# A change to a kernel

A Trainium2 kernel in raw Bass. Each change is traced through the code before it is run; then its result is given, and at the end why.

## The inputs

From the reference program:

~~~python
kernel_name = 'mk_cond_seq_d2_seqx_r4_d7c5d6'
~~~

The reference program's inputs, by name, type and shape:

~~~text
x: float32 [64, 64, 512]
itok_B_17_1546: int32 [64]
itok_B_1_2: int32 [64]
_lenS: int32 [64]
L0_cond_Wq: float32 [512, 512]
L0_cond_Wk: float32 [512, 512]
L0_cond_Wv: float32 [512, 512]
L0_cond_Wp: float32 [512, 512]
L0_cond_bp: float32 [512]
L0_cond_cW1: float32 [512, 2048]
L0_cond_cb1: float32 [2048]
L0_cond_cW2: float32 [2048, 512]
L0_cond_cb2: float32 [512]
L0_cond_mW1: float32 [1024, 2048]
L0_cond_mb1: float32 [2048]
L0_cond_mW2: float32 [2048, 512]
L0_cond_mb2: float32 [512]
L1_cond_W_down: float32 [3, 512, 256]
L1_cond_b_down: float32 [3, 256]
L1_cond_W_up: float32 [3, 256, 512]
L1_cond_b_up: float32 [3, 512]
L1_cond_gamma: float32 [3, 512]
L1_cond_beta: float32 [3, 512]
~~~

## The kernel

This version passes the check below. Parts that the changes do not touch are left out, as marked.

~~~python
from contextlib import ExitStack
import concourse.bass as bass
from concourse import mybir
P = 128
F32 = mybir.dt.float32
F32R = mybir.dt.float32r
I32 = mybir.dt.int32
ALU = mybir.AluOpType
ACT = mybir.ActivationFunctionType
AX_X = mybir.AxisListType.X
B, S, D = 64, 64, 512
H = 4 * D
R, KD = 3, 256
TOK = 512
NT = B * S // TOK
BT = TOK // S
DC = D // P
JH = H // P
NP = TOK // P
SCALE = float(D) ** -0.5
LN_EPS = 1e-5
W1_STAGE, W1_RING, W2_RING = 4, 8, 2
W1_AHEAD = 4
QT, QA, QC, QM = DC, DC, JH, 2 * JH
Q_PRE = QT + QA + QC
Q_ITER = QT + QM + QA + QC
G_PRE = DC + DC + JH
G_ITER = DC + JH + DC + JH
LATE = B - BT
NG = 2 * R
NPAIR = B // 2 + 2 * ((R - 1) // 2)
NSLOT = 2 * NPAIR
UNROLL = 4
LOOPS = (NPAIR - 3) // UNROLL
CB1, MB1, BP, CB2, MB2 = 0, JH, 2 * JH, 2 * JH + DC, 2 * JH + 2 * DC
NBIAS = 2 * JH + 3 * DC
def program(nc, xT, xk, w1c, w1m, w2c, w2m, wqT, wkT, wvT, wp, bias, target, role,
            wd, wu, bd, bu, gamma, beta, out):
    wa_dram = nc.dram_tensor("wa_blocks", (2 * DC, P, D), F32).ap()
    z_dram = nc.dram_tensor("z_by_batch", (B, P, DC * S), F32).ap()
    ctx = ExitStack()
    with ctx:
        def sb(name, shape, dt=F32, on=ctx):
            return on.enter_context(nc.sbuf_tensor(name, shape, dt))
        def sem(name):
            return ctx.enter_context(nc.semaphore(name))
        def f32(ap):
            return ap.bitcast(F32)
        def hl(name, shape, on=ctx):
            return sb(name + "_hi", shape, F32R, on), sb(name + "_lo", shape, F32R, on)
# ... lines 51 to 69 left out
        t_hi, t_lo = hl("t", [P, DC, TOK], early)
        y_hi, y_lo = hl("y", [P, DC, TOK], early)
# ... lines 72 to 77 left out
            before = sb("before", [B, B], on=tile0)
# ... lines 79 to 90 left out
            rows_f = sb("rows_f", [R, KD + D], on=tile0)
            rows_hi, rows_lo = hl("rows", [R, KD + D], tile0)
# ... lines 93 to 99 left out
        w1_st = sb("w1_st", [P, W1_STAGE, D], on=main)
        w1_hi, w1_lo = hl("w1", [P, W1_RING, D], main)
        a_hi, a_lo = hl("a", [P, DC, TOK], main)
        c_hi, c_lo = hl("c", [P, DC, TOK], main)
# ... lines 104 to 140 left out
        def bank(name):
            return ctx.enter_context(nc.psum_tensor(name, [P, 512], F32))
        hb = [bank("hb0"), bank("hb1")]
        acc = [bank(f"acc{c}") for c in range(DC)]
        sp_bank = bank("scores")
        y_bank = bank("yb")
        def s_parts(bank):
            return bank[:, 0:2 * P].rearrange("p (h n) -> p h n", h=2)
        def pt_part(bank):
            return bank[:, 2 * P:3 * P]
        def y_parts(bank):
            return bank[:].rearrange("p (c h n) -> p c h n", c=2, h=2)
# ... lines 153 to 159 left out
        w1_hi_s, w1_lo_s = sem("w1_hi_split"), sem("w1_lo_split")
# ... lines 161 to 176 left out
        ohb_s, zero_p = sem("onehot_bias"), sem("p_exp_zeroed")
        qk_loaded = [sem(f"wq_wk_loaded{k}") for k in range(DC)]
        wv_loaded, wp_loaded = sem("wv_loaded"), sem("wp_loaded")
        qw_hi, qw_lo = sem("projection_hi"), sem("projection_lo")
        wa_mm, wa_out, wa_stored = sem("product_mm"), sem("product_out"), sem("product_stored")
        sort_in, sort_v, sort_mm, sorted_s = sem("roles_loaded"), sem("sort_vector"), sem("sort_mm"), sem("order_ready")
        l1_loaded, l1_hi, l1_lo = [sem("down_loaded"), sem("up_loaded")], sem("adapter_hi"), sem("adapter_lo")
        rows_loaded = sem("bias_rows_loaded")
        row_hi, row_lo, row_in = sem("bias_row_hi"), sem("bias_row_lo"), sem("bias_row_moved")
        gb_loaded, ones_s, mhalf_s = sem("gamma_beta_loaded"), sem("ones_ready"), sem("minus_half")
        zl = [sem(f"z_loaded{k}") for k in range(4)]
# ... lines 188 to 191 left out
        a_stored = [sem("first_stored0"), sem("first_stored1")]
        b_stored = [sem("second_stored0"), sem("second_stored1")]
        zb_rows = zb[:].rearrange("p b c s -> p (b c s)").rearrange("p (k n) -> p k n", k=DC)
        def bcol(col):
            return bias_sb[:, col:col + 1]
        block = ctx.enter_context(nc.Block())
        @block.sync
        def _(sp):
            for k in range(DC):
                sp.dma_start(xr[:, k, :], wqT[:, k, :]).then_inc(qk_loaded[k], 16)
                sp.dma_start(zb_rows[:, k, :], wkT[:, k, :]).then_inc(qk_loaded[k], 16)
            sp.dma_start(x_st[:], xT[0]).then_inc(x0_loaded, 16)
            sp.dma_start(wv_st[:], wvT).then_inc(wv_loaded, 16)
            sp.dma_start(role_i[:], role).then_inc(sort_in, 16)
            sp.dma_start(bias_sb[:], bias).then_inc(const_in, 16)
            sp.dma_start(tgt_i[:], target.to_broadcast([P, B])).then_inc(const_in, 16)
            sp.wait_ge(qw_lo, 2 * DC)
            sp.dma_start(zb_rows, wp).then_inc(wp_loaded, 16)
            for r in range(R):
                sp.dma_start(f32(brow[0:1, r, :]), f32(rows_hi[r:r + 1, :])).then_inc(row_in, 16)
                sp.dma_start(f32(brow[1:2, r, :]), f32(rows_lo[r:r + 1, :])).then_inc(row_in, 16)
            for k in range(2):
                sp.wait_ge(wa_out, DC * (k + 1))
                sp.dma_start(wa_dram[k * DC:(k + 1) * DC].rearrange("j p n -> p j n"), w1_st[:]).then_inc(wa_stored, 16)
            sp.wait_ge(wa_stored, 32)
            def load_w1(q, k, src, reuse=True):
                if reuse:
                    sp.wait_ge(w1_lo_s, q - (W1_STAGE - 1))
                sp.dma_start(w1_st[:, k % W1_STAGE, :], src).then_inc(w1_loaded[k % W1_STAGE], 16)
            def load_w2(n, k, src, reuse=True):
                if reuse:
                    sp.wait_ge(w2_lo_s, n - (W2_RING - 1))
                sp.dma_start(w2_st[:, k % W2_RING, :], src).then_inc(w2_loaded[k % W2_RING], 16)
            def head(q, n_end, src, w2_last, w2_next):
                for c in range(W1_AHEAD):
                    load_w1(q + c, c, src[c])
                    if w2_last is w2c:
                        load_w2(n_end - 3 + c, JH - 3 + c, w2_last[JH - 3 + c] if c < 3 else w2_next[0])
                    elif c % 2:
                        load_w2(n_end - 1 + c // 2, JH - 1 + c // 2, w2_last[JH - 1] if c == 1 else w2_next[0])
            def body_m(q, n):
                for k in range(W1_AHEAD, QM):
                    load_w1(q + k, k, w1m[k])
                    if k % 2:
                        j = (k - W1_AHEAD) // 2 + 1
                        load_w2(n + j, j, w2m[j])
            def body_c(q, n):
                for k in range(W1_AHEAD, QC):
                    load_w1(q + k, k, w1c[k])
                    load_w2(n + k - 3, k - 3, w2c[k - 3], reuse=not (isinstance(n, int) and k - 3 < W2_RING))
# ... lines 242 to 261 left out
            def load_z(n, slot):
                for k, table in enumerate((first_t, second_t)):
                    b = sp.value_load(table[0:1, bass.ds(n, 1)], min_val=0, max_val=B - 1)
                    sp.dma_start(zs[:, slot, k, :, :].rearrange("p c s -> p (c s)"),
                                 z_dram[bass.ds(b, 1)].rearrange("o p f -> (o p) f")).then_inc(zl[slot], 16)
            def store_second(n, slot):
                b = sp.value_load(second_t[0:1, bass.ds(n, 1)], min_val=0, max_val=B - 1)
                dst = out[bass.ds(b, 1)].rearrange("o s d -> (o s) d")
                sp.wait_ge(yo_s, n + 1)
                sp.wait_ge(a_stored[slot], (n - slot) * 8 + 16)
                sp.dma_start(dst, yo[S:2 * S, slot, :]).then_inc(b_stored[slot], 16)
# ... lines 273 to 276 left out
            for n in range(4):
                load_z(n, n)
            sp.wait_ge(w1_lo_s, q + QM)
            sp.wait_ge(w2_lo_s, n_end)
            sp.dma_start(gam[:], gamma.to_broadcast([P, R, D])).then_inc(gb_loaded, 16)
# ... lines 282 to 285 left out
            def unit(m, u, load):
                if load:
                    sp.wait_ge(zl_s, m + 3)
                    load_z(m + 6, (u + 2) % 4)
                store_second(m, u % 2)
# ... lines 291 to 302 left out
        def _(pool):
            pool.dma_start(rows_f[:, 0:KD], bd).then_inc(rows_loaded, 16)
            pool.dma_start(rows_f[:, KD:KD + D], bu).then_inc(rows_loaded, 16)
            nc.gpsimd.memset(ident[:], 0.0).then_inc(pool_c, 1)
            nc.gpsimd.memset(before[:], 1.0).then_inc(pool_c, 1)
# ... lines 308 to 320 left out
            def load_xk(t, p):
                pool.dma_start(xk_st[:, p % 2, :], xk[bass.ds(t * NP + p, 1)].rearrange("o p d -> (o p) d")
                               ).then_inc(xk_loaded[p % 2], 16)
# ... lines 324 to 330 left out
            with pool.Fori(0, NT - 1) as i:
                for p in range(NP):
                    pool.wait_ge(xk_lo_s, i * NP + (NP + p - 1))
                    load_xk(i + 1, p)
                pool.wait_ge(x_lo_s, i * DC + 2 * DC)
# ... lines 336 to 349 left out
            def inverse_std(n, slot, reuse):
                pool.wait_ge(ve_s, n + 1)
                if reuse:
                    pool.wait_ge(yn_s, n - 1)
                nc.gpsimd.tensor_tensor(rstd[:, slot:slot + 1], veps[:, slot:slot + 1], mhalf[:],
                                        ALU.pow).then_inc(rstd_s, 1)
                pool.wait_ge(rstd_s, n + 1)
                nc.gpsimd.tensor_tensor(nbias[:, slot:slot + 1], negm[:, slot:slot + 1], rstd[:, slot:slot + 1],
                                        ALU.mult).then_inc(nb_s, 1)
            def store_first(n, slot):
                b = pool.value_load(first_t[0:1, bass.ds(n, 1)], min_val=0, max_val=B - 1)
                dst = out[bass.ds(b, 1)].rearrange("o s d -> (o s) d")
                pool.wait_ge(yo_s, n + 1)
                pool.dma_start(dst, yo[0:S, slot, :]).then_inc(a_stored[slot], 16)
            inverse_std(0, 0, False)
            inverse_std(1, 1, False)
            store_first(0, 0)
            with pool.Fori(0, LOOPS) as k:
                for u in range(UNROLL):
                    inverse_std(k * UNROLL + (2 + u), u % 2, True)
                    store_first(k * UNROLL + (1 + u), (1 + u) % 2)
            for n in range(LOOPS * UNROLL + 2, NPAIR):
                inverse_std(n, n % 2, True)
                store_first(n - 1, (n - 1) % 2)
            store_first(NPAIR - 1, (NPAIR - 1) % 2)
            for s in range(2):
                pool.wait_ge(a_stored[s], 16 * ((NPAIR + 1 - s) // 2))
        @block.scalar
        def _(act):
            for k in range(DC):
                act.wait_ge(qk_loaded[k], 32)
                nc.scalar.copy(t_hi[:, k, :], xr[:, k, :]).then_inc(qw_hi, 1)
                nc.scalar.copy(y_hi[:, k, :], zb_rows[:, k, :]).then_inc(qw_hi, 1)
            def split_w1(q, k):
                if isinstance(q, int) and q < 2 * DC:
                    act.wait_ge(wa_out, DC if q < DC else 2 * DC)
                else:
                    act.wait_ge(w1_loaded[k % W1_STAGE], (q - 2 * DC - k % W1_STAGE) * (16 // W1_STAGE) + 16)
                nc.scalar.copy(w1_hi[:, k % W1_RING, :], w1_st[:, k % W1_STAGE, :]).then_inc(w1_hi_s, 1)
            def split_w2(n, k):
                act.wait_ge(w2_loaded[k % W2_RING], (n - k % W2_RING) * (16 // W2_RING) + 16)
                act.wait_ge(acc_mm, n - 1)
                nc.scalar.copy(w2_hi[:, k % W2_RING, :], w2_st[:, k % W2_RING, :]).then_inc(w2_hi_s, 1)
            def split_x(t, c):
                if isinstance(t, int) and t == 0:
                    act.wait_ge(x0_loaded, 16)
                else:
                    act.wait_ge(x_loaded, t * 16)
                nc.scalar.copy(x_hi[:, c, :], x_st[:, c, :]).then_inc(x_hi_s, 1)
            def softmax(m):
                act.wait_ge(nmx_s, m + 1)
                for k in range(2):
                    r = slice(k * S, (k + 1) * S)
                    ins = nc.scalar.activation(pe_[r, r], s_sb[r, :], ACT.Exp, bias=nmx[r, :], scale=SCALE,
                                               accum_out=rs[r, :])
                ins.then_inc(exp_s, 1)
            def split_xk(m, p):
                act.wait_ge(xk_loaded[p % 2], (m - p % 2) * 8 + 16)
                nc.scalar.copy(xk_hi[:], xk_st[:, p % 2, :]).then_inc(xk_hi_s, 1)
            def split_pt(m, bank):
                act.wait_ge(pt_mm, m + 1)
                nc.scalar.copy(pt_hl[:, 0], pt_part(bank)).then_inc(pt_hi_s, 1)
            def split_y(m, p, h):
                act.wait_ge(y_sum, m * 2 + h + 1)
                nc.scalar.copy(y_hi[:, 2 * h:2 * h + 2, p * P:(p + 1) * P], y_sb[:, 2 * h:2 * h + 2]).then_inc(y_hi_s, 1)
            def attention(m, s):
                p = s // 4
                if s % 4 == 0:
                    softmax(m + p)
                if s % 4 == 1:
                    split_pt(m + p, sp_bank)
                    split_xk(m + p, p)
                if s % 4 == 2:
                    split_y(m + p, p, 0)
                    split_y(m + p, p, 1)
            def stage_a(g, q, pos):
                for c in range(DC):
                    act.wait_ge(h_mm, g + c + 1)
                    nc.scalar.activation(a_hi[:, c, :], hb[c % 2][:], ACT.Identity,
                                         bias=bcol(BP + c)).then_inc(h_hi_s, 1)
                    split_w1(q + c + W1_AHEAD, pos + c + W1_AHEAD)
            def gelu(g, j, col):
                act.wait_ge(h_mm, g + j + 1)
                act.wait_ge(h_lo_s, g + j - 1)
                nc.scalar.activation(h_hi[:, j % 2, :], hb[j % 2][:], ACT.Gelu, bias=bcol(col + j))
                nc.scalar.activation(hf[:, j % 2, :], hb[j % 2][:], ACT.Gelu,
                                     bias=bcol(col + j)).then_inc(h_hi_s, 1)
            def stage_c(g, q, pos, n, x_next):
                for j in range(JH):
                    split_w1(q + j + W1_AHEAD, pos + j + W1_AHEAD)
                    gelu(g, j, CB1)
                    split_w2(n + j + 1, j + 1)
                    if 4 <= j < 4 + DC:
                        split_x(x_next, j - 4)
# ... lines 444 to 456 left out
                            split_z(j - (JH - 2), j - (JH - 2))
            def split_l1(j):
                for load, w, j0 in ((0, wd_hi, 4), (1, wu_hi, 10)):
                    if j0 <= j < j0 + R:
                        act.wait_ge(l1_loaded[load], 16)
                        nc.scalar.copy(w[:, j - j0].rearrange("p k n -> p (k n)"), l1_st[:, j - j0, :]).then_inc(l1_hi, 1)
            def split_z(n, slot):
                if isinstance(n, int) and n < 2:
                    act.wait_ge(l1_lo, 2 * R)
                act.wait_ge(zl[slot], (n - slot) * 8 + 32)
                nc.scalar.copy(z_hi[:, slot].rearrange("p c (k s) -> p c k s", k=2),
                               zs[:, slot].rearrange("p k c s -> p c k s")).then_inc(zh_s, 1)
            def cms_hi(t):
                for c in range(DC):
                    act.wait_ge(cf_s, t * DC + c + 1)
                    nc.scalar.copy(c_hi[:, c, :], cf[:, c, :]).then_inc(c_hi_s, 1)
            for c in range(DC):
                split_x(0, c)
            for k in range(DC):
                split_w1(k, k)
            act.wait_ge(wv_loaded, 16)
            for c in range(DC):
                act.wait_ge(h_mm, c + 1)
                nc.scalar.copy(t_hi[:, c, :], hb[c % 2][:]).then_inc(h_hi_s, 1)
                if c == 0:
                    act.wait_ge(wp_loaded, 16)
                nc.scalar.copy(a_hi[:, c, :], wv_st[:, c, :]).then_inc(qw_hi, 1)
                nc.scalar.copy(c_hi[:, c, :], zb_rows[:, c, :]).then_inc(qw_hi, 1)
            act.wait_ge(zero_p, 1)
            softmax(0)
            for p in range(NP):
                split_pt(p, s_banks0[p % 2])
                split_xk(p, p)
                if p + 1 < NP:
                    softmax(p + 1)
                else:
                    for k in range(2):
                        split_w1(DC + k, DC + k)
                split_y(p, p, 0)
                split_y(p, p, 1)
            for k in range(2, DC):
                split_w1(DC + k, DC + k)
            stage_a(DC, QT, QT)
            act.wait_ge(row_in, 2 * R * 16)
            act.wait_ge(w2_loaded[0], 16)
            nc.scalar.copy(w2_hi[:, 0, :], w2_st[:, 0, :]).then_inc(w2_hi_s, 1)
            for j in range(JH):
                split_w1(QT + QA + j + W1_AHEAD, j + W1_AHEAD)
                gelu(2 * DC, j, CB1)
                if j == 0:
                    act.wait_ge(w2_loaded[1], 16)
                    nc.scalar.copy(w2_hi[:, 1, :], w2_st[:, 1, :]).then_inc(w2_hi_s, 1)
                else:
                    split_w2(j + 1, j + 1)
                if 4 <= j < 4 + DC:
                    split_x(1, j - 4)
            with act.Fori(0, NT - 1) as i:
                g = i * G_ITER + G_PRE
                q = i * Q_ITER + Q_PRE
                n = i * (2 * JH) + JH
                for c in range(DC):
                    for e in ((), (0, 1), (2,), (3,))[c]:
                        act.wait_ge(cf_s, i * DC + e + 1)
                        nc.scalar.copy(c_hi[:, e, :], cf[:, e, :]).then_inc(c_hi_s, 1)
                    act.wait_ge(h_mm, g + c + 1)
                    nc.scalar.copy(t_hi[:, c, :], hb[c % 2][:]).then_inc(h_hi_s, 1)
                    split_w1(q + c + W1_AHEAD, c + W1_AHEAD)
                stage_m(g + DC, q + QT, QT, n, i * NP + NP)
# ... lines 525 to 529 left out
            def gelu_pair(n, slot):
                act.wait_ge(d_mm, n + 1)
                nc.scalar.activation(hs[:, slot, :], d_ps[slot][:, 0:KD], ACT.Gelu).then_inc(gelu_s, 1)
            def normalise(n, slot):
                act.wait_ge(nb_s, n + 1)
                nc.scalar.activation(yn[:, slot, :], u_ps[slot][:], ACT.Identity, bias=nbias[:, slot:slot + 1],
                                     scale=rstd[:, slot:slot + 1]).then_inc(yn_s, 1)
            def unit(n, u, z, d, norm):
                act.wait_ge(ht_mm, n + 1)
                nc.scalar.copy(ht_hi[:, u % 2, :], ht_ps[u % 2][:, 0:KD]).then_inc(ht_hi_s, 1)
                early = isinstance(n, int) and n == 1
                if early:
# ... lines 542 to 554 left out
            with act.Fori(0, LOOPS) as k:
                for u in range(UNROLL):
                    unit(k * UNROLL + (2 + u), 2 + u, True, True, True)
            for n in range(LOOPS * UNROLL + 2, NPAIR):
                unit(n, n % 4, n + 3 < NPAIR, n + 1 < NPAIR, True)
            normalise(NPAIR - 1, (NPAIR - 1) % 2)
        @block.vector
        def _(dve):
            nc.vector.memset(pe_[:], 0.0).then_inc(zero_p, 1)
            nc.vector.memset(ones[:], 1.0).then_inc(const_s, 1)
            dve.wait_ge(pool_c, 7)
            nc.vector.tensor_copy(ident_r[:], ident[:]).then_inc(const_s, 1)
            def split_projection(n, lo, hi, src):
                dve.wait_ge(qw_hi, n + 1)
                nc.vector.tensor_tensor(lo, src, f32(hi), ALU.subtract).then_inc(qw_lo, 1)
            nc.vector.memset(ones2f[:], 1.0).then_inc(ones_s, 1)
            dve.wait_ge(ones_s, 1)
            nc.vector.tensor_copy(ones2[:], ones2f[:]).then_inc(ones_s, 1)
            dve.wait_ge(rows_loaded, 32)
            nc.vector.tensor_copy(rows_hi[:], rows_f[:]).then_inc(row_hi, 1)
            dve.wait_ge(row_hi, 1)
            nc.vector.tensor_tensor(rows_lo[:], rows_f[:], f32(rows_hi[:]), ALU.subtract).then_inc(row_lo, 1)
            for k in range(DC):
                split_projection(2 * k, t_lo[:, k, :], t_hi[:, k, :], xr[:, k, :])
                split_projection(2 * k + 1, y_lo[:, k, :], y_hi[:, k, :], zb_rows[:, k, :])
            def product(m):
                dve.wait_ge(wa_mm, m + 1)
                if m == DC:
                    dve.wait_ge(w1_lo_s, DC)
                    dve.wait_ge(wa_stored, 16)
                k = m % DC
                nc.vector.tensor_copy(w1_st[:, :, k * P:(k + 1) * P],
                                      acc[k][:].rearrange("p (j n) -> p j n", j=DC)).then_inc(wa_out, 1)
            def onehot_bias():
                dve.wait_ge(const_in, 32)
                nc.vector.tensor_copy(tgt_f[:], tgt_i[:]).then_inc(const_s, 1)
                dve.wait_ge(const_s, 3)
                for c in range(DC):
                    nc.vector.tensor_scalar(ohb[:, c, :], tgt_f[:], iota_p[:, c:c + 1], bcol(CB2 + c),
                                            ALU.is_equal, ALU.add).then_inc(ohb_s, 1)
            did = [0]
            def link(ins):
                did[0] += 1
                ins.then_inc(sort_v, 1)
                dve.wait_ge(sort_v, did[0])
            def sort_groups():
                dve.wait_ge(sort_in, 16)
                link(nc.vector.tensor_copy(role_f[:], role_i[:]))
                link(nc.vector.tensor_scalar(role_f[:], role_f[:], 0.0, float(R - 1), ALU.max, ALU.min))
                link(nc.vector.tensor_copy(batch_f[:, 0:1], iota_p[0:B, 0:1]))
                link(nc.vector.memset(batch_f[:, 1:2], 1.0))
                link(nc.vector.tensor_copy(batch_f[:, 2:3], role_f[:]))
                link(nc.vector.tensor_scalar(group_f[:], batch_f[:, 0:1], float(LATE), float(R), ALU.is_ge, ALU.mult))
                link(nc.vector.tensor_tensor(group_f[:], group_f[:], role_f[:], ALU.add))
                link(nc.vector.tensor_scalar(onehot[:], iota_f[0:B, 0:NG], group_f[:], None, ALU.is_equal))
            def sort_slots():
                dve.wait_ge(sort_mm, 2)
                for r in range(NG):
# ... lines 613 to 621 left out
                link(nc.vector.tensor_scalar(slot1[:], iota_f[0:B, :], rank[:], None, ALU.is_equal))
            def sort_pairs():
                dve.wait_ge(sort_mm, 3)
                link(nc.vector.tensor_copy(slots[:].rearrange("o v n k -> o (v n k)"), y_bank[0:1, 64:64 + 3 * NSLOT]))
# ... lines 626 to 633 left out
                nc.vector.tensor_copy(second_t[:], pick[:, 2]).then_inc(sorted_s, 1)
            def split_w1(q, k):
                dve.wait_ge(w1_hi_s, q + 1)
                nc.vector.tensor_tensor(w1_lo[:, k % W1_RING, :], w1_st[:, k % W1_STAGE, :],
                                        f32(w1_hi[:, k % W1_RING, :]), ALU.subtract).then_inc(w1_lo_s, 1)
            def split_w2(n, k):
                dve.wait_ge(w2_hi_s, n + 1)
                nc.vector.tensor_tensor(w2_lo[:, k % W2_RING, :], w2_st[:, k % W2_RING, :],
                                        f32(w2_hi[:, k % W2_RING, :]), ALU.subtract).then_inc(w2_lo_s, 1)
            def split_x(t, c):
                dve.wait_ge(x_hi_s, t * DC + c + 1)
                nc.vector.tensor_tensor(x_lo[:, c, :], x_st[:, c, :], f32(x_hi[:, c, :]),
                                        ALU.subtract).then_inc(x_lo_s, 1)
            def row_max(m, bank):
                dve.wait_ge(s_mm, m + 1)
                parts = s_parts(bank).rearrange("p h n -> p n h")
                for k in range(2):
                    r = slice(k * S, (k + 1) * S)
                    ins = nc.vector.reduce_sum(s_sb[r, :], parts[r, r, :], AX_X)
                ins.then_inc(s_sum, 1)
                dve.wait_ge(s_sum, m + 1)
                nc.vector.reduce_max(mx[:], s_sb[:], AX_X).then_inc(mx_s, 1)
                dve.wait_ge(mx_s, m + 1)
                nc.vector.tensor_scalar(nmx[:], mx[:], -SCALE, None, ALU.mult).then_inc(nmx_s, 1)
            def normalise_p(m):
                dve.wait_ge(exp_s, m + 1)
                nc.vector.reciprocal(rinv[:], rs[:]).then_inc(rinv_s, 1)
                dve.wait_ge(rinv_s, m + 1)
                nc.vector.tensor_scalar(pn[:], pe_[:], rinv[:], None, ALU.mult).then_inc(pn_s, 1)
            def split_xk(m, p):
                dve.wait_ge(xk_hi_s, m + 1)
                nc.vector.tensor_tensor(xk_lo[:], xk_st[:, p % 2, :], f32(xk_hi[:]),
                                        ALU.subtract).then_inc(xk_lo_s, 1)
            def split_pt(m, bank):
                dve.wait_ge(pt_hi_s, m + 1)
                nc.vector.tensor_tensor(pt_hl[:, 1], pt_part(bank), f32(pt_hl[:, 0]), ALU.subtract).then_inc(pt_lo_s, 1)
            def sum_y(m, h, bank):
                dve.wait_ge(y_mm, m * 2 + h + 1)
                nc.vector.reduce_sum(y_sb[:, 2 * h:2 * h + 2], y_parts(bank).rearrange("p c h n -> p c n h"),
                                     AX_X).then_inc(y_sum, 1)
            def split_y(m, p, h):
                dve.wait_ge(y_hi_s, m * 2 + h + 1)
                half = (slice(None), slice(2 * h, 2 * h + 2), slice(p * P, (p + 1) * P))
                nc.vector.tensor_tensor(y_lo[half], y_sb[:, 2 * h:2 * h + 2], f32(y_hi[half]),
                                        ALU.subtract).then_inc(y_lo_s, 1)
            def attention(m, s):
                p = s // 4
                if s % 4 == 0:
                    row_max(m + p, sp_bank)
                    normalise_p(m + p)
                if s % 4 == 1:
                    split_pt(m + p, sp_bank)
                    split_xk(m + p, p)
                if s % 4 == 2:
                    split_y(m + p, p, 0)
                    sum_y(m + p, 1, y_bank)
                    split_y(m + p, p, 1)
            def t_lo_half(g, c):
                dve.wait_ge(h_hi_s, g + c + 1)
                nc.vector.tensor_tensor(t_lo[:, c, :], hb[c % 2][:], f32(t_hi[:, c, :]),
                                        ALU.subtract).then_inc(h_lo_s, 1)
            def stage_a(g, q, pos, between=None):
                for c in range(DC):
                    dve.wait_ge(h_hi_s, g + c + 1)
                    nc.vector.scalar_tensor_tensor(out=a_lo[:, c, :], in0=hb[c % 2][:], scalar=bcol(BP + c),
                                                   in1=f32(a_hi[:, c, :]), op0=ALU.add,
                                                   op1=ALU.subtract).then_inc(h_lo_s, 1)
                    split_w1(q + c + W1_AHEAD, pos + c + W1_AHEAD)
                    if between and c:
                        between(c - 1)
                if between:
                    between(DC - 1)
            def h_lo_half(g, j):
                dve.wait_ge(h_hi_s, g + j + 1)
                nc.vector.tensor_tensor(h_lo[:, j % 2, :], hf[:, j % 2, :], f32(h_hi[:, j % 2, :]),
                                        ALU.subtract).then_inc(h_lo_s, 1)
            def stage_c(g, q, pos, n, x_next, more={}):
                for j in range(JH):
                    split_w1(q + j + W1_AHEAD, pos + j + W1_AHEAD)
                    h_lo_half(g, j)
                    split_w2(n + j + 1, j + 1)
                    if 4 <= j < 4 + DC:
                        split_x(x_next, j - 4)
                    if j in more:
                        more[j]()
# ... lines 719 to 736 left out
            def split_l1(j):
                for w_hi, w_lo, j0, at in ((wd_hi, wd_lo, 4, 0), (wu_hi, wu_lo, 10, R)):
                    if j0 <= j < j0 + R:
                        r = j - j0
                        dve.wait_ge(l1_hi, at + r + 1)
                        nc.vector.tensor_tensor(w_lo[:, r].rearrange("p k n -> p (k n)"), l1_st[:, r, :],
                                                f32(w_hi[:, r]).rearrange("p k n -> p (k n)"),
                                                ALU.subtract).then_inc(l1_lo, 1)
            def split_z(n, slot):
                dve.wait_ge(zh_s, n + 1)
                nc.vector.tensor_tensor(z_lo[:, slot].rearrange("p c (k s) -> p c k s", k=2),
                                        zs[:, slot].rearrange("p k c s -> p c k s"),
                                        f32(z_hi[:, slot]).rearrange("p c (k s) -> p c k s", k=2),
                                        ALU.subtract).then_inc(zl_s, 1)
            def batches(ap):
                return ap.rearrange("p (b s) -> p b s", s=S)
            def cms_f32(t, c, n_end):
                if c == 0:
                    dve.wait_ge(acc_mm, n_end)
                oh = ohb[:, c, bass.ds(t * BT, BT)]
                nc.vector.tensor_tensor(batches(cf[:, c, :]), batches(acc[c][:]),
                                        oh.unsqueeze(2).to_broadcast([P, BT, S]),
                                        ALU.add).then_inc(cf_s, 1)
            def add_x(t, c):
                dve.wait_ge(cf_s, t * DC + c + 1)
                dve.wait_ge(xr_loaded, t * 16 + 16)
                nc.vector.tensor_tensor(xr[:, c, :], xr[:, c, :], cf[:, c, :], ALU.add).then_inc(xr_sum, 1)
            def cms_lo(t, c):
                dve.wait_ge(c_hi_s, t * DC + c + 1)
                nc.vector.tensor_tensor(c_lo[:, c, :], cf[:, c, :], f32(c_hi[:, c, :]),
                                        ALU.subtract).then_inc(c_lo_s, 1)
            def z_chunk(t, c, n_end):
                if c == 0:
                    dve.wait_ge(acc_mm, n_end)
                    dve.wait_ge(xr_sum, t * DC + DC)
                nc.vector.scalar_tensor_tensor(out=zt[:, c % 2, :], in0=acc[c][:], scalar=bcol(MB2 + c),
                                               in1=xr[:, c, :], op0=ALU.add, op1=ALU.add).then_inc(zt_s, 1)
                dve.wait_ge(zt_s, t * DC + c + 1)
                nc.vector.tensor_scalar(zb[:, :, c, :], batches(zt[:, c % 2, :]), 0.0, 1.0,
                                        ALU.max, ALU.min).then_inc(z_ready, 1)
            for c in range(DC):
                split_x(0, c)
            for m in range(DC):
                product(m)
            for k in range(DC):
                split_w1(k, k)
            for c in range(DC):
                t_lo_half(0, c)
                split_projection(2 * DC + 2 * c, a_lo[:, c, :], a_hi[:, c, :], wv_st[:, c, :])
                split_projection(2 * DC + 2 * c + 1, c_lo[:, c, :], c_hi[:, c, :], zb_rows[:, c, :])
            row_max(0, s_banks0[0])
            normalise_p(0)
            product(DC)
            for p in range(NP):
                split_pt(p, s_banks0[p % 2])
                split_xk(p, p)
                if p + 1 < NP:
                    row_max(p + 1, s_banks0[(p + 1) % 2])
                    normalise_p(p + 1)
                    product(DC + p + 1)
                else:
                    for k in range(2):
                        split_w1(DC + k, DC + k)
                for h in range(2):
                    sum_y(p, h, y_banks0[h])
                    split_y(p, p, h)
                if p == 1:
                    sort_groups()
            for k in range(2, DC):
                split_w1(DC + k, DC + k)
            stage_a(DC, QT, QT)
            split_w2(0, 0)
            stage_c(2 * DC, QT + QA, 0, 0, 1, {2: onehot_bias, 6: sort_slots, 12: sort_pairs})
            dve.wait_ge(ohb_s, DC)
            with dve.Fori(0, NT - 1) as i:
                g = i * G_ITER + G_PRE
                q = i * Q_ITER + Q_PRE
                n = i * (2 * JH) + JH
                t_lo_half(g, 0)
                split_w1(q + W1_AHEAD, W1_AHEAD)
                cms_f32(i, 0, n)
                cms_f32(i, 1, n)
                cms_lo(i, 0)
                t_lo_half(g, 1)
                split_w1(q + 1 + W1_AHEAD, 1 + W1_AHEAD)
                cms_f32(i, 2, n)
                cms_lo(i, 1)
                t_lo_half(g, 2)
                split_w1(q + 2 + W1_AHEAD, 2 + W1_AHEAD)
                cms_f32(i, 3, n)
                cms_lo(i, 2)
                t_lo_half(g, 3)
                split_w1(q + 3 + W1_AHEAD, 3 + W1_AHEAD)
                cms_lo(i, 3)
                stage_m(g + DC, q + QT, QT, n, i, i * NP + NP)
                qa, ga = q + QT + QM, g + DC + JH
                stage_a(ga, qa, QT + QM, between=lambda c: z_chunk(i, c, n + JH))
                stage_c(ga + DC, qa + QA, 0, n + JH, i + 2)
            g, q, n = (NT - 1) * G_ITER + G_PRE, (NT - 1) * Q_ITER + Q_PRE, (NT - 1) * 2 * JH + JH
# ... lines 836 to 842 left out
            def stats(n, slot):
                dve.wait_ge(u_mm, n + 1)
                nc.vector.bn_stats(st6[:], u_ps[slot][:]).then_inc(st_s, 1)
            def moments(n, slot):
                nc.vector.bn_aggr(mv[:], st6[:]).then_inc(mv_s, 1)
                dve.wait_ge(mv_s, n + 1)
                nc.vector.tensor_scalar(negm[:, slot:slot + 1], mv[:, 0:1], -1.0, None, ALU.mult)
                nc.vector.tensor_scalar(veps[:, slot:slot + 1], mv[:, 1:2], LN_EPS, None, ALU.add).then_inc(ve_s, 1)
# ... lines 851 to 863 left out
            def unit(n, u, z, tail, scale, reuse):
# ... lines 865 to 870 left out
                nc.vector.tensor_tensor(ht_lo[:, u % 2, :], ht_ps[u % 2][:, 0:KD], f32(ht_hi[:, u % 2, :]),
                                        ALU.subtract).then_inc(ht_lo_s, 1)
                if tail:
                    moments(n - 1, (u - 1) % 2)
# ... lines 875 to 893 left out
            stats(NPAIR - 1, (NPAIR - 1) % 2)
            dve.wait_ge(st_s, NPAIR)
            dve.wait_ge(ve_s, NPAIR - 1)
            moments(NPAIR - 1, (NPAIR - 1) % 2)
            for n in (NPAIR - 2, NPAIR - 1):
                scale_shift(n, n % 2, True)
        @block.tensor
        def _(pe):
            def mm3(ps, w, x, first, last):
                nc.tensor.matmul(ps, w[0], x[0], start=first, stop=False)
                nc.tensor.matmul(ps, w[0], x[1], start=False, stop=False)
                return nc.tensor.matmul(ps, w[1], x[0], start=False, stop=last)
            def chunk(pair, k, cols):
                return [half[:, k, cols] for half in pair]
            ALL = slice(0, TOK)
            def w1_block(k, c):
                cols = slice(c * P, (c + 1) * P)
                return w1_hi[:, k % W1_RING, cols], w1_lo[:, k % W1_RING, cols]
            def product(m):
                lhs, rhs = ((t_hi, t_lo), (y_hi, y_lo)) if m < DC else ((a_hi, a_lo), (c_hi, c_lo))
                rows = slice((m % DC) * P, (m % DC + 1) * P)
                if m == DC:
                    pe.wait_ge(wa_out, DC)
                for k in range(DC):
                    if m % DC == 0:
                        pe.wait_ge(qw_lo, m // DC * 2 * DC + 2 * k + 2)
                    ins = mm3(acc[m % DC][:], chunk(lhs, k, rows), chunk(rhs, k, ALL), k == 0, k == DC - 1)
                ins.then_inc(wa_mm, 1)
            def sort_counts():
                pe.wait_ge(sort_v, 8)
                nc.tensor.matmul(y_bank[0:B, 0:NG], before[:], onehot[:], start=True, stop=True).then_inc(sort_mm, 1)
                nc.tensor.matmul(y_bank[0:B, NG:2 * NG], ones[:], onehot[:], start=True, stop=True).then_inc(sort_mm, 1)
            def sort_gather():
                pe.wait_ge(sort_v, 8 + 2 * NG + 1 + (NG - 1) + 4)
                for v in range(3):
                    ins = nc.tensor.matmul(y_bank[0:1, 64 + v * NSLOT:64 + (v + 1) * NSLOT], batch_f[:, v:v + 1],
                                           slot1[:], start=True, stop=True)
                ins.then_inc(sort_mm, 1)
            def project(g, c, w, x, first=None):
                if first is not None:
                    pe.wait_ge(w1_lo_s, first)
                else:
                    pe.wait_ge(h_lo_s, g + c - 1)
                for k in range(DC):
                    ins = mm3(hb[c % 2][:], w1_block(w + c, k), chunk(x, k, ALL), k == 0, k == DC - 1)
                ins.then_inc(h_mm, 1)
            def half_step(pos, bank, kq, x, first, last, ready=None):
                for k in range(DC):
                    if ready is not None and k in (0, DC - 1):
                        pe.wait_ge(h_lo_s, ready - (k == 0))
                    ins = mm3(hb[bank][:], w1_block(pos + kq, k), chunk(x, k, ALL), first and k == 0, last and k == DC - 1)
                if last:
                    ins.then_inc(h_mm, 1)
            def second_layer(g_next, j, free=None):
                pe.wait_ge(h_lo_s, g_next)
                if free is not None:
                    pe.wait_ge(*free)
                for c in range(DC):
                    cols = slice(c * P, (c + 1) * P)
                    ins = mm3(acc[c][:], (w2_hi[:, j % W2_RING, cols], w2_lo[:, j % W2_RING, cols]),
                              (h_hi[:, j % 2, :], h_lo[:, j % 2, :]), j == 0, j == JH - 1)
                ins.then_inc(acc_mm, 1)
            def scores(m, p, bank):
                cols = slice(p * P, (p + 1) * P)
                wide = s_parts(bank)
                rest = wide[:, 1]
                for k in range(DC):
                    if k:
                        nc.tensor.matmul(rest, t_lo[:, k, cols], x_hi[:, k, cols], start=False, stop=False)
                    ins = nc.tensor.matmul(wide, t_hi[:, k, cols], x_hl[:, :, k, cols], start=k == 0,
                                           stop=k == DC - 1)
                    if k == 0:
                        nc.tensor.matmul(rest, t_lo[:, k, cols], x_hi[:, k, cols], start=False, stop=False)
                ins.then_inc(s_mm, 1)
            def turn_p(m, bank):
                pe.wait_ge(pn_s, m + 1)
                nc.tensor.transpose(pt_part(bank), pn[:], ident[:]).then_inc(pt_mm, 1)
            def values(m, h, bank):
                if h == 0:
                    pe.wait_ge(pt_lo_s, m + 1)
                    pe.wait_ge(xk_lo_s, m + 1)
                    if not isinstance(m, int) or m:
                        pe.wait_ge(y_lo_s, m * 2)
                elif bank is y_bank:
                    pe.wait_ge(y_sum, m * 2 + 1)
                wide = y_parts(bank)
                for c in range(2):
                    cols = slice((2 * h + c) * P, (2 * h + c + 1) * P)
                    nc.tensor.matmul(wide[:, c], xk_hi[:, cols], pt_hl[:], start=True, stop=False)
                    ins = nc.tensor.matmul(wide[:, c, 1], xk_lo[:, cols], pt_hl[:, 0], start=False, stop=True)
                ins.then_inc(y_mm, 1)
            def attention(m, s, before_second_layer):
                p = s // 4
                if before_second_layer:
                    if s % 4 == 2:
                        values(m + p, 0, y_bank)
                    return
                if s % 4 == 0:
                    scores(m + p, p, sp_bank)
                if s % 4 == 1:
                    turn_p(m + p, sp_bank)
                if s % 4 == 2:
                    values(m + p, 1, y_bank)
            def stage_c(g, free, more={}):
                for j in range(JH):
                    half_step(0, j % 2, j, (a_hi, a_lo), True, True, g if j == 0 else None)
                    if j:
                        second_layer(g + j, j - 1, free if j == 1 else None)
                    if j in more:
                        more[j]()
            def stage_m(g, pos, t, pair, flush=None):
                pe.wait_ge(h_lo_s, g - 1)
                half_step(pos, 0, 0, (a_hi, a_lo), True, False)
                if flush:
                    flush()
                pe.wait_ge(h_lo_s, g)
                half_step(pos, 1, 2, (a_hi, a_lo), True, False)
                pe.wait_ge(c_lo_s, t * DC + DC)
                half_step(pos, 0, 1, (c_hi, c_lo), False, True)
                if pair is not None:
                    attention(pair, 0, False)
                half_step(pos, 1, 3, (c_hi, c_lo), False, True)
                second_layer(g + 1, 0, (cf_s, t * DC + DC))
                if pair is not None:
                    attention(pair, 1, False)
                for j in range(2, JH):
                    half_step(pos, j % 2, 2 * j, (a_hi, a_lo), True, False)
                    half_step(pos, j % 2, 2 * j + 1, (c_hi, c_lo), False, True)
                    if pair is not None:
                        attention(pair, j, True)
                    second_layer(g + j, j - 1)
                    if pair is not None:
                        attention(pair, j, False)
            for m in range(DC):
                product(m)
            pe.wait_ge(x_lo_s, DC)
            for c in range(DC):
                project(0, c, 0, (x_hi, x_lo), first=c + 1 if c < 2 else None)
            pe.wait_ge(h_lo_s, DC)
            scores(0, 0, s_banks0[0])
            product(DC)
            for p in range(NP):
                turn_p(p, s_banks0[p % 2])
                if p + 1 < NP:
                    scores(p + 1, p + 1, s_banks0[(p + 1) % 2])
                    product(DC + p + 1)
                for h in range(2):
                    values(p, h, y_banks0[h])
            pe.wait_ge(y_lo_s, 2 * NP)
            for c in range(DC):
                project(DC, c, QT, (y_hi, y_lo), first=QT + c + 1 if c < 2 else None)
            stage_c(2 * DC, None, {4: sort_counts, 10: sort_gather})
            with pe.Fori(0, NT - 1) as i:
                g = i * G_ITER + G_PRE
                pe.wait_ge(x_lo_s, i * DC + 2 * DC)
                project(g, 0, 0, (x_hi, x_lo))
                second_layer(g, JH - 1)
                for c in range(1, DC):
                    project(g, c, 0, (x_hi, x_lo))
                stage_m(g + DC, QT, i, i * NP + NP)
                ga = g + DC + JH
                pe.wait_ge(y_lo_s, i * (2 * NP) + 4 * NP)
                project(ga, 0, QT + QM, (y_hi, y_lo))
                second_layer(ga, JH - 1)
                for c in range(1, DC):
                    project(ga, c, QT + QM, (y_hi, y_lo))
                stage_c(ga + DC, (zt_s, i * DC + DC))
            g = (NT - 1) * G_ITER + G_PRE
            stage_m(g, 0, NT - 1, None, flush=lambda: second_layer(g, JH - 1))
# ... lines 1063 to 1066 left out
            def pair_role(n):
                return pe.value_load(role_t[0:1, bass.ds(n, 1)], min_val=0, max_val=R - 1)
            def rows(ap, r):
                return ap[:, bass.ds(r, 1)].rearrange("p o n -> p (o n)")
            def down(n, u):
                r = pair_role(n)
                pe.wait_ge(zl_s, n + 1)
                ps = d_ps[u % 2][:, 0:KD]
                nc.tensor.matmul(ps, ones2[:], rows(brow[:, :, 0:KD], r), start=True, stop=False)
                for k in range(DC):
                    w = [rows(half[:, :, k, :], r) for half in (wd_hi, wd_lo)]
                    ins = mm3(ps, (z_hi[:, u % 4, k, :], z_lo[:, u % 4, k, :]), w, False, k == DC - 1)
                ins.then_inc(d_mm, 1)
            def turn(n, u, reuse):
                r = pair_role(n)
                pe.wait_ge(gelu_s, n + 1)
                for k in range(KD // P):
                    ins = nc.tensor.transpose(ht_ps[u % 2][:, k * P:(k + 1) * P], hs[:, u % 2, k * P:(k + 1) * P],
                                              ident[:])
                ins.then_inc(ht_mm, 1)
                ps = u_ps[u % 2]
                if reuse:
# ... lines 1089 to 1097 left out
            def up(n, u, r):
                pe.wait_ge(ht_lo_s, n + 1)
                for k in range(KD // P):
                    w = [rows(half[:, :, k, :], r) for half in (wu_hi, wu_lo)]
                    cols = slice(k * P, (k + 1) * P)
                    ins = mm3(u_ps[u % 2][:], (ht_hi[:, u % 2, cols], ht_lo[:, u % 2, cols]), w, False,
                              k == KD // P - 1)
                ins.then_inc(u_mm, 1)
            def unit(n, u, d, reuse):
                r = turn(n, u, reuse)
                if d:
                    down(n + 1, u + 1)
                up(n, u, r)
# ... lines 1111 to 1118 left out
def kernel(**inputs):
# ... lines 1120 to 1122 left out
    a = {k.removeprefix("L0_cond_").removeprefix("L1_cond_"): np.asarray(v) for k, v in inputs.items()}
    def rows(w):
        return w.reshape(-1, P, w.shape[-1]).transpose(1, 0, 2)
    def blocks(w):
        k, n = w.shape
        return w.reshape(k // D, DC, P, n // P, P).transpose(3, 0, 2, 1, 4).reshape(-1, P, D)
# ... lines 1129 to 1152 left out
    args = [nc.dram_tensor(n, v.shape, mybir.dt.from_np(v.dtype), kind="ExternalInput").ap() for n, v in arrays.items()]
    out = nc.dram_tensor("out", (B, S, D), F32, kind="ExternalOutput").ap()
# ... lines 1155 to 1158 left out
~~~

## The check

Each version is built for the chip and then run in the instruction-level simulator with its race detector on. The run must end, and the outputs must be finite and agree with the reference within bounds. A version can fail by a data race, a semaphore race, a deadlock, NaN or inf, wrong values, a read of memory that it has not written, or a refusal by the build. The simulator fills memory that was never written with NaN and refuses most reads of bytes that still belong to an earlier tile.

## Change 1, to the kernel above

~~~diff
--- before.py
+++ after.py
@@ -380,6 +380,14 @@
                 act.wait_ge(qk_loaded[k], 32)
                 nc.scalar.copy(t_hi[:, k, :], xr[:, k, :]).then_inc(qw_hi, 1)
                 nc.scalar.copy(y_hi[:, k, :], zb_rows[:, k, :]).then_inc(qw_hi, 1)
+            def product(m):
+                act.wait_ge(wa_mm, m + 1)
+                if m == DC:
+                    act.wait_ge(w1_lo_s, DC)
+                    act.wait_ge(wa_stored, 16)
+                k = m % DC
+                nc.scalar.copy(w1_st[:, :, k * P:(k + 1) * P],
+                               acc[k][:].rearrange("p (j n) -> p j n", j=DC)).then_inc(wa_out, 1)
             def split_w1(q, k):
                 if isinstance(q, int) and q < 2 * DC:
                     act.wait_ge(wa_out, DC if q < DC else 2 * DC)
@@ -472,6 +480,8 @@
                     nc.scalar.copy(c_hi[:, c, :], cf[:, c, :]).then_inc(c_hi_s, 1)
             for c in range(DC):
                 split_x(0, c)
+            for m in (1, 3):
+                product(m)
             for k in range(DC):
                 split_w1(k, k)
             act.wait_ge(wv_loaded, 16)
@@ -487,13 +497,16 @@
             for p in range(NP):
                 split_pt(p, s_banks0[p % 2])
                 split_xk(p, p)
+                if p:
+                    split_y(p - 1, p - 1, 0)
+                    split_y(p - 1, p - 1, 1)
                 if p + 1 < NP:
                     softmax(p + 1)
-                else:
-                    for k in range(2):
-                        split_w1(DC + k, DC + k)
-                split_y(p, p, 0)
-                split_y(p, p, 1)
+                product(DC + p)
+            for k in range(2):
+                split_w1(DC + k, DC + k)
+            split_y(NP - 1, NP - 1, 0)
+            split_y(NP - 1, NP - 1, 1)
             for k in range(2, DC):
                 split_w1(DC + k, DC + k)
             stage_a(DC, QT, QT)
@@ -570,19 +583,11 @@
             nc.vector.memset(ones2f[:], 1.0).then_inc(ones_s, 1)
             dve.wait_ge(ones_s, 1)
             nc.vector.tensor_copy(ones2[:], ones2f[:]).then_inc(ones_s, 1)
-            dve.wait_ge(rows_loaded, 32)
-            nc.vector.tensor_copy(rows_hi[:], rows_f[:]).then_inc(row_hi, 1)
-            dve.wait_ge(row_hi, 1)
-            nc.vector.tensor_tensor(rows_lo[:], rows_f[:], f32(rows_hi[:]), ALU.subtract).then_inc(row_lo, 1)
             for k in range(DC):
                 split_projection(2 * k, t_lo[:, k, :], t_hi[:, k, :], xr[:, k, :])
                 split_projection(2 * k + 1, y_lo[:, k, :], y_hi[:, k, :], zb_rows[:, k, :])
-            def product(m):
-                dve.wait_ge(wa_mm, m + 1)
-                if m == DC:
-                    dve.wait_ge(w1_lo_s, DC)
-                    dve.wait_ge(wa_stored, 16)
-                k = m % DC
+            def product(k):
+                dve.wait_ge(wa_mm, k + 1)
                 nc.vector.tensor_copy(w1_st[:, :, k * P:(k + 1) * P],
                                       acc[k][:].rearrange("p (j n) -> p j n", j=DC)).then_inc(wa_out, 1)
             def onehot_bias():
@@ -776,7 +781,11 @@
                                         ALU.max, ALU.min).then_inc(z_ready, 1)
             for c in range(DC):
                 split_x(0, c)
-            for m in range(DC):
+            dve.wait_ge(rows_loaded, 32)
+            nc.vector.tensor_copy(rows_hi[:], rows_f[:]).then_inc(row_hi, 1)
+            dve.wait_ge(row_hi, 1)
+            nc.vector.tensor_tensor(rows_lo[:], rows_f[:], f32(rows_hi[:]), ALU.subtract).then_inc(row_lo, 1)
+            for m in (0, 2):
                 product(m)
             for k in range(DC):
                 split_w1(k, k)
@@ -786,27 +795,25 @@
                 split_projection(2 * DC + 2 * c + 1, c_lo[:, c, :], c_hi[:, c, :], zb_rows[:, c, :])
             row_max(0, s_banks0[0])
             normalise_p(0)
-            product(DC)
             for p in range(NP):
                 split_pt(p, s_banks0[p % 2])
                 split_xk(p, p)
                 if p + 1 < NP:
                     row_max(p + 1, s_banks0[(p + 1) % 2])
+                if p:
+                    split_y(p - 1, p - 1, 0)
+                    split_y(p - 1, p - 1, 1)
+                if p + 1 < NP:
                     normalise_p(p + 1)
-                    product(DC + p + 1)
-                else:
-                    for k in range(2):
-                        split_w1(DC + k, DC + k)
                 for h in range(2):
                     sum_y(p, h, y_banks0[h])
-                    split_y(p, p, h)
-                if p == 1:
-                    sort_groups()
-            for k in range(2, DC):
+            split_y(NP - 1, NP - 1, 0)
+            split_y(NP - 1, NP - 1, 1)
+            for k in range(DC):
                 split_w1(DC + k, DC + k)
             stage_a(DC, QT, QT)
             split_w2(0, 0)
-            stage_c(2 * DC, QT + QA, 0, 0, 1, {2: onehot_bias, 6: sort_slots, 12: sort_pairs})
+            stage_c(2 * DC, QT + QA, 0, 0, 1, {1: sort_groups, 3: onehot_bias, 6: sort_slots, 12: sort_pairs})
             dve.wait_ge(ohb_s, DC)
             with dve.Fori(0, NT - 1) as i:
                 g = i * G_ITER + G_PRE
@@ -909,16 +916,18 @@
             def w1_block(k, c):
                 cols = slice(c * P, (c + 1) * P)
                 return w1_hi[:, k % W1_RING, cols], w1_lo[:, k % W1_RING, cols]
-            def product(m):
-                lhs, rhs = ((t_hi, t_lo), (y_hi, y_lo)) if m < DC else ((a_hi, a_lo), (c_hi, c_lo))
-                rows = slice((m % DC) * P, (m % DC + 1) * P)
-                if m == DC:
+            def product_rows(m, k, lhs, rhs):
+                rows = slice(m * P, (m + 1) * P)
+                ins = mm3(acc[m][:], chunk(lhs, k, rows), chunk(rhs, k, ALL), k == 0, k == DC - 1)
+                if k == DC - 1:
+                    ins.then_inc(wa_mm, 1)
+            def product2(m):
+                if m == 0:
                     pe.wait_ge(wa_out, DC)
                 for k in range(DC):
-                    if m % DC == 0:
-                        pe.wait_ge(qw_lo, m // DC * 2 * DC + 2 * k + 2)
-                    ins = mm3(acc[m % DC][:], chunk(lhs, k, rows), chunk(rhs, k, ALL), k == 0, k == DC - 1)
-                ins.then_inc(wa_mm, 1)
+                    if m == 0:
+                        pe.wait_ge(qw_lo, 2 * DC + 2 * k + 2)
+                    product_rows(m, k, (a_hi, a_lo), (c_hi, c_lo))
             def sort_counts():
                 pe.wait_ge(sort_v, 8)
                 nc.tensor.matmul(y_bank[0:B, 0:NG], before[:], onehot[:], start=True, stop=True).then_inc(sort_mm, 1)
@@ -1024,19 +1033,21 @@
                     second_layer(g + j, j - 1)
                     if pair is not None:
                         attention(pair, j, False)
-            for m in range(DC):
-                product(m)
+            for k in range(DC):
+                pe.wait_ge(qw_lo, 2 * k + 2)
+                for m in range(DC):
+                    product_rows(m, k, (t_hi, t_lo), (y_hi, y_lo))
             pe.wait_ge(x_lo_s, DC)
             for c in range(DC):
                 project(0, c, 0, (x_hi, x_lo), first=c + 1 if c < 2 else None)
             pe.wait_ge(h_lo_s, DC)
             scores(0, 0, s_banks0[0])
-            product(DC)
+            product2(0)
             for p in range(NP):
                 turn_p(p, s_banks0[p % 2])
                 if p + 1 < NP:
                     scores(p + 1, p + 1, s_banks0[(p + 1) % 2])
-                    product(DC + p + 1)
+                    product2(p + 1)
                 for h in range(2):
                     values(p, h, y_banks0[h])
             pe.wait_ge(y_lo_s, 2 * NP)
~~~

### Trace

1. The hunks in order.
   - ACT gains `product(m)`, which waits `wa_mm`, and for m == DC also `w1_lo_s` and `wa_stored`. It reads `acc[k]`, writes a column block of `w1_st` and increments `wa_out`.
   - ACT prologue: `product(1)` and `product(3)` come after `split_x(0, c)`.
   - ACT pair loop: `split_y` lags one pair, `product(DC + p)` joins, and `split_w1(DC + k)` leaves the loop.
   - DVE: the block that makes `rows_hi`/`rows_lo` from `rows_f` leaves its place before the `split_projection` loop, and `product` is simplified.
   - DVE: that block reappears after `split_x(0, c)`, followed by products 0 and 2.
   - DVE pair loop: `split_y` lags, the products leave, and `sort_groups` moves to `stage_c` j = 1.
   - PE: `product_rows` and `product2` replace `product`; the first four products run k outer, m inner.

2. First-round products. PE at k = 0 starts `acc[0]`..`acc[3]` with `start` on four different banks. At k = 3 the `wa_mm` increments come for m = 0, 1, 2, 3 in order. DVE products 0 and 2 wait 1 and 3; ACT products 1 and 3 wait 2 and 4. Could an engine read a bank that PE still writes? Each bank's last matmul carries the increment that the reader needs, and the Trainium skill states that matmuls complete in program order. Banks stay separate, so interleaved groups do not clear each other's bits.

3. `wa_out` now has two incrementing engines. Can a wait for DC = 4 be met by other increments? Second-round increments need `wa_mm` ≥ 5, and `product2(0)` begins with `pe.wait_ge(wa_out, DC)`. Exactly four increments precede it, all required. The wait for 8 needs all eight. In round two all come from ACT, in order. This closes.

4. Second-round writes to `w1_st`. ACT `product(4)` waits `w1_lo_s` ≥ 4 (DVE's readers finished) and `wa_stored` ≥ 16 (first store landed). ACT's own `split_w1(0..3)` reads precede DVE's via `w1_hi_s`. Products 5 to 7 follow on ACT. Operands are fp32 PSUM to fp32 SBUF on ScalarE, which is legal.

5. Pair loop, deadlock question.
   - p = 0: ACT runs split_pt(0), split_xk(0), softmax(1), product(4). DVE runs split_pt(0), split_xk(0), row_max(1), normalise_p(1), sum_y(0, 0), sum_y(0, 1). PE runs turn_p(0), scores(1), product2(1), values(0, 0), values(0, 1).
   - softmax(1) needs row_max(1), which needs scores(1). product(4) needs product2(0), issued before the loop.
   - p = 1: split_pt(1) needs turn_p(1), which needs normalise_p(1), already issued. ACT split_y(0) needs `y_sum` 1 and 2, from DVE's iteration 0. DVE's split_y(0) follows row_max(2); scores(2) comes after turn_p(1) and does not need values(1). values(1, 0) waits `y_lo_s` ≥ 2, given by DVE split_y(0).
   - p = 3: no row_max; split_y(2), then sum_y(3), then split_y(3) after the loop. ACT does product(7), split_w1(4), split_w1(5), split_y(3). PE's `y_lo_s` ≥ 8 is reached. No cycle.

6. `y_sb` with the lag: sum_y(1, 0) overwrites `y_sb` behind its wait on `y_mm` ≥ 3, which PE increments only after its own wait `y_lo_s` ≥ 2, so after split_y(0, 0) and split_y(0, 1). Those waited on `y_hi_s` 1 and 2, so ACT's reads are over too. values(1) rewriting the y banks waits `y_lo_s` ≥ 2, which follows both sums. This closes.

7. `sort_groups` at `stage_c` j = 1: PE's `sort_counts` at j = 4 waits `sort_v` ≥ 8. DVE reaches that count without needing anything PE does at j = 4, and `sort_slots` at j = 6 waits `sort_mm` ≥ 2. The interior of `sort_slots` is left out, but its place is unchanged.

8. The moved rows block. Its own waits go with it: `rows_loaded` ≥ 32 and `row_hi` ≥ 1. Who reads `rows_hi` and `rows_lo`? The SP queue does:
   `sp.wait_ge(qw_lo, 2 * DC)`
   `sp.dma_start(zb_rows, wp).then_inc(wp_loaded, 16)`
   `sp.dma_start(f32(brow[0:1, r, :]), f32(rows_hi[r:r + 1, :])).then_inc(row_in, 16)`
   and the same for `rows_lo`, for r = 0, 1, 2. These lines are contiguous, with no omission mark among them. Nothing on SP up to there waits on `row_hi`, `row_lo` or `rows_loaded`.

9. What ordered those DMAs before the change? DVE wrote `rows_hi` and `rows_lo` first, then ran the eight `split_projection` calls whose increments bring `qw_lo` to 8 = 2 * DC. SP's wait for 8 thus stood behind DVE's earlier writes in its queue.

10. After the change DVE order is: eight projections (`qw_lo` reaches 8), four `split_x(0, c)`, wait `rows_loaded`, copy to `rows_hi`, subtract to `rows_lo`. SP is released at `qw_lo` = 8 and issues six DMAs out of `rows_hi`/`rows_lo`, while DVE still has four 512-element fp32 subtractions before the first write. Does another event hold SP back? `qw_lo` increments after the eighth come later, and the wait needs only 8. The `wp` DMA ahead is asynchronous, and the skill says DMAs on one queue are not ordered by issue; it has no link to the rows block anyway. `row_in` is only waited on by consumers of `brow`, such as ACT's `act.wait_ge(row_in, 2 * R * 16)`. So no path orders the DVE writes before the DMA reads.

11. Does the reverse order exist, making it merely stale data? DVE's rows block waits only on `rows_loaded` and `row_hi`, not on `row_in`. Neither direction is ordered: write and read of the same SBUF bytes are a data race on every schedule. By timing the DMA would probably take bytes not yet written. That is the same fault seen another way.

12. Ranking: the products, shared `wa_out`, lagged splits and sort move all close. The rows block is the certain fault, and it occurs in the prologue ahead of any output. The race detector should name it as unordered accesses to `rows_hi`/`rows_lo`. An unwritten read is the next likely label, NaN after that. The expected outcome is failure by a data race.

Verdict before the run: it fails with a data race (chance of passing: 4 in 100).

### Result

The version failed with a data race.

~~~text
RaceCondition: Single-core race (core 0)
WRITE(rows_hi) without proper synchronization with prior op READ(rows_hi) that updates bias_row_moved to 16, but this WRITE only waited on bias_row_moved >= 0. The prior op is SDMA packets on HWDGE queue of SP (qSPDynamicHW) engines 0,1,2,3,4,5,6,7,8,9,10,11,12,13,14,15 (#14 on engine 0).
Prior Instruction I-67 :  SP DMACopy out=[dt.float32@brow_set:[[2304, 1], [48, 16], [1, 48]]] in=[dt.float32@rows_hi_set:[[768, 1], [48, 16], [1, 48]]] queue=qSPDynamicHW mode=Copy oob_is_err=True cce_op=AluOpType.bypass single_packet=False ant_dge_precooked=False  update:S[bias_row_moved]+=16
Current Instruction I-2882 : DVE TensorCopy wait:S[bias_rows_loaded]>=32 out=[dt.float32r@rows_hi_set:[[768, 3], [1, 768]]] in=[dt.float32@rows_f_set:[[768, 3], [1, 768]]]  update:S[bias_row_hi]++1
~~~

## Trying a fix

Step 10 found it: I-2882, DVE's `rows_hi` copy, is unordered with I-67, SP's read of `rows_hi` that brings `bias_row_moved` to 16. The `rows_lo` reads share the slip. SP must wait for `row_lo`, whose increment follows both writes.

~~~diff
--- before.py
+++ after.py
@@ -208,4 +208,5 @@
             sp.wait_ge(qw_lo, 2 * DC)
             sp.dma_start(zb_rows, wp).then_inc(wp_loaded, 16)
+            sp.wait_ge(row_lo, 1)
             for r in range(R):
                 sp.dma_start(f32(brow[0:1, r, :]), f32(rows_hi[r:r + 1, :])).then_inc(row_in, 16)
~~~

The single `row_lo` increment follows the subtraction, which itself waited for `row_hi`, so all six reads come after both writes. DVE reaches it with inputs already issued: `x0_loaded` precedes SP's wait and Pool fills `rows_f`, so no cycle forms. The `wp` load still starts earlier. The products, lagged splits and moved sort appear ordered; left-out buffer lifetimes remain the main risk of a hidden second fault. Chance of passing: 90 in 100.

The patched version passed the check.

The run confirms that one wait orders the reads of `rows_hi` and `rows_lo` behind both writes; the patched version was not run on a chip. It cures the fault without undoing the move. SP now issues its six `brow` DMAs after DVE's four `split_x` calls and the rows block. SP's next wait, `wa_out` at DC, already needed DVE products that follow this block, so it gains no dependence.

## Why change 1 failed

A wait on a semaphore covers another engine's writes only if they precede the counted increment. In the kernel before the change, the row writes stood ahead of all eight `split_projection` calls on DVE, so the SP wait on `qw_lo` covered them by position alone.

A chip could give wrong results too: the Trainium skill's overview says engines run in parallel and synchronize only through semaphores, so the DMA could move old bytes into `brow`, which feeds the adapter matmul. Not run on a chip.

The trace in hindsight. The forecast was right. Steps 8 to 10 decided it, and their counts of eight projections and six `brow` DMAs hold on recount.

Step 10 is wrong in one detail: it calls ACT's wait on `row_in` a wait by a consumer of `brow`, but no printed ACT line reads `brow`. Its printed reader is PE's `down`. The verdict does not rest on this, since that ACT wait does not hold back the DVE writes of the rows block. Step 11 says the DMA "would probably take bytes not yet written"; the message fits that order, with the read as prior operation, but names only the race.

The passing patched version settles the doubts closed in steps 2 to 7, the shared `wa_out` and lagged splits, as far as the simulator goes. Step 7 rested partly on left-out `sort_slots`.

To carry over. When a block of writes is moved later on an engine's queue, list every reader on other queues and check whether the increment that its wait counts still comes after the moved writes. It may be the block's own increment or that of any later compute instruction of that engine.
